# A change to a kernel

A Trainium2 kernel in Tile for eight cores. Each change is traced through the code before it is run; then its result is given, and at the end why.

## The inputs

From the reference program:

~~~python
kernel_name = 'mk_seq_postln_d1_jaxref_r4_8d1ddb'
~~~

The reference program's inputs, by name, type and shape, before any split over the cores:

~~~text
L0_attn_x: bfloat16 [4, 1024, 512]
L0_attn_Wq: bfloat16 [512, 1024]
L0_attn_Wk: bfloat16 [512, 256]
L0_attn_Wv: bfloat16 [512, 256]
L0_attn_Wo: bfloat16 [1024, 512]
L0_attn_lambda_q1: bfloat16 [32]
L0_attn_lambda_k1: bfloat16 [32]
L0_attn_lambda_q2: bfloat16 [32]
L0_attn_lambda_k2: bfloat16 [32]
L0_attn_gn_w: bfloat16 [1024]
L0_attn_gn_b: bfloat16 [1024]
L0_ffn_W_up: bfloat16 [2048, 512]
L0_ffn_W_gate: bfloat16 [2048, 512]
L0_ffn_W_down: bfloat16 [512, 2048]
~~~

## The kernel

This version passes the check below. Parts that the changes do not touch are left out, as marked.

~~~python
import math
import ml_dtypes
import numpy as np
import concourse.bass as bass
import concourse.tile as tile
from concourse import mybir
BF = mybir.dt.bfloat16
F32 = mybir.dt.float32
I32 = mybir.dt.int32
ACT = mybir.ActivationFunctionType
ALU = mybir.AluOpType
AX = mybir.AxisListType
ENG = mybir.EngineType
GROUP = [list(range(8))]
T = 1024
# ... lines 16 to 18 left out
def input_shard_spec():
    j = ("core_b", "hbm")
    r = ("core_a", "core_b", "hbm")
    return {
        "L0_attn_Wq": (None, j),
        "L0_attn_Wk": (None, j),
        "L0_attn_Wv": (None, j),
# ... lines 26 to 31 left out
def _tables():
    d = np.arange(128) % 32
    inv = 1.0 / 10000.0 ** ((d // 2) * 2 / 32.0)
    ang = inv[:, None] * np.arange(T)[None, :]
    cossin = np.concatenate([np.cos(ang), np.sin(ang)], axis=1)
    rot = np.zeros((128, 128), np.float32)
    for p in range(0, 128, 2):
        rot[p + 1, p] = -1.0
        rot[p, p + 1] = 1.0
    ident = np.eye(128, dtype=np.float32)
    blk = np.kron(np.eye(2), np.ones((64, 64))).astype(np.float32) / 64.0
    bf = ml_dtypes.bfloat16
    return cossin.astype(bf), np.concatenate([rot, ident], axis=1).astype(bf), blk
def kernel(tc, ins, outs):
    nc = tc.nc
    x = ins["L0_attn_x"]
    out = outs[0]
    cossin_np, rotid_np, blk_np = _tables()
    cs_d = nc.inline_tensor(cossin_np, name="cs_tab")
    ri_d = nc.inline_tensor(rotid_np, name="ri_tab")
    bo_d = nc.inline_tensor(blk_np, name="bo_tab")
    with (
        tc.tile_pool(name="const", bufs=1) as cp,
        tc.tile_pool(name="big", bufs=5) as bp,
# ... lines 56 to 103 stand in the diff
        neghalf = cp.tile([128, 2], F32, name="neghalf")
        nc.gpsimd.memset(neghalf[:], -0.5)
        onesf = cp.tile([128, 128], F32, name="onesf")
        nc.gpsimd.memset(onesf[:], 1.0 / (2048 * 512))
        one1 = cp.tile([128, 1], F32, name="one1")
        nc.gpsimd.memset(one1[:], 1.0)
        vaug = []
        for b in range(2):
            va = cp.tile([128, 8, 65], BF, name=f"va{b}")
            nc.gpsimd.memset(va[:, :, 64:65], 1.0)
            vaug.append(va)
        wk = cp.tile([128, 4, 2, 64], BF, name="wk")
        for c in range(2):
            nc.vector.tensor_copy(out=wk[:, :, c, :], in_=wk1[:])
        pwarm = psS.tile([128, 2, 512], F32, tag="S", name="pwarm")
# ... lines 119 to 137 stand in the diff
                else:
                    pp = psM.tile([128, 512], F32, tag="m", name=f"pp{b}{h}{blk}")
# ... lines 140 to 157 stand in the diff
                nc.tensor.matmul(pr, lhsT=rot, rhs=qs[:], start=True, stop=True)
# ... lines 159 to 204 stand in the diff
            nc.vector.tensor_reduce(out=tot[:], in_=W["allp"][:].rearrange("p r f -> p f r"), axis=AX.X, op=ALU.add)
            pw = psM.tile([128, 512], F32, tag="m", name="pw")
            nc.tensor.matmul(pw[:, 0:3], lhsT=onesf[:], rhs=tot[:], start=True, stop=True)
            sc = cp.tile([128, 3], F32, name="wsc")
            nc.vector.tensor_scalar(out=sc[:], in0=pw[:, 0:3], scalar1=1e-8, scalar2=None, op0=ALU.add)
            th = cp.tile([128, 2, 3], F32, name="wth")
            nc.vector.tensor_scalar(out=th[:, 0, :], in0=sc[:], scalar1=0.5, scalar2=None, op0=ALU.mult)
            nc.vector.tensor_scalar(out=th[:, 1, :], in0=sc[:], scalar1=-0.5, scalar2=None, op0=ALU.mult)
            ssum = cp.tile([128, 1], F32, name="ssum")
            nc.vector.tensor_tensor(out=ssum[:], in0=sc[:, 1:2], in1=sc[:, 2:3], op=ALU.mult)
# ... lines 215 to 222 stand in the diff
            tq = wnat[:, n, :]
            na, nb = (2, 4) if n < 2 else (4, 2)
            ws = W["wsend"][:, n * 1024 : (n + 1) * 1024].rearrange("p (k a c) -> p a k c", k=nb, a=na)
            ni = na // 2
            pt = psM.tile([128, ni, nb, 128], BF, tag="m", name=f"wtp{n}{half}")
            for i in range(ni):
                for k in range(nb):
                    s = ((half * ni + i) * nb + k) * 128
                    nc.tensor.transpose(pt[:, i, k, :], tq[:, s : s + 128], ident)
            nc.vector.tensor_copy(out=ws[:, half * ni : (half + 1) * ni, :, :], in_=pt[:])
        def ternary_send():
            wall = cp.tile([128, 8, 3072], BF, name="wall")
            with tc.collective(replica_groups=GROUP, shared_outs=[wall[:]], sems=1) as cc:
                (s0,) = cc.sems
                inc = cc.remote_dma_broadcast_einops(wall[:], W["wsend"][:], remote_sem=s0, repeat="R p f -> S p R f")
                cc.wait_inc(s0, inc, acquire=[wall[:]])
            W["wall"] = wall
        OTs = [bp.tile([128, 2, T], BF, tag="OT", bufs=2, name=f"OT{b}") for b in range(2)]
# ... lines 241 to 249 stand in the diff
        NS = len(steps)
        Stile, etile, accs = {}, {}, {}
        def scores(u):
            b, i, blk, j0, n = steps[u]
            qr = qk[b]
            S = [psS.tile([128, 2, 512], F32, tag="S", name=f"S{u}_{p}") for p in range(2)]
            for jj in range(n):
                j = j0 + jj
                for rg in range(4):
                    ps = slice(rg * 32, rg * 32 + 32)
                    nc.tensor.matmul(
                        S[rg // 2][:, rg % 2, jj * 128 : (jj + 1) * 128],
                        lhsT=qr[ps, 2, j * 128 : (j + 1) * 128],
                        rhs=qr[ps, blk, i * 128 : (i + 1) * 128],
                        start=True, stop=True, skip_group_check=True,
                    )
            Stile[u] = S
        def exps(u, p):
            b, i, blk, j0, n = steps[u]
            e = wp.tile([128, 2, 512], BF, tag="e", bufs=6, name=f"e{u}_{p}")
            nc.scalar.activation(out=e[:, :, 0 : n * 128], in_=Stile[u][p][:, :, 0 : n * 128], func=ACT.Exp, scale=SCALE)
            if j0 + n == i + 1:
                dg = e[:, :, (n - 1) * 128 : n * 128]
                nc.gpsimd.affine_select(out=dg, in_=dg, pattern=[[0, 2], [1, 128]], compare_op=ALU.is_ge, fill=0.0, base=0, channel_multiplier=-1)
            etile[u, p] = e
        def av(u, p):
            b, i, blk, j0, n = steps[u]
            if j0 == 0 and p == 0:
                accs[b, i, blk] = psM.tile([128, 4, 65], F32, tag="m", name=f"acc{b}{i}{blk}")
            acc = accs[b, i, blk]
            e = etile.pop((u, p))
            for jj in range(n):
                for m in range(2):
                    nc.tensor.matmul(
                        acc[:, 2 * p + m, :],
                        lhsT=e[:, m, jj * 128 : (jj + 1) * 128],
                        rhs=vaug[b][:, j0 + jj, :],
                        start=(j0 == 0 and jj == 0 and p == 0 and m == 0),
                        stop=(j0 + jj == i),
                        skip_group_check=True,
                    )
            if p == 1 and j0 + n == i + 1:
                finish_block(b, i, blk, acc)
        def finish_block(b, i, blk, acc):
            if blk == 0:
                Os[b, i] = wp.tile([128, 2, 128], BF, tag="O", bufs=3, name=f"O{b}{i}")
            O = Os[b, i]
            rl = rls[b][:, 2 * i + blk, :]
            nc.vector.reciprocal(out=rl, in_=acc[:, :, 64])
            nrm = wp.tile([128, 2, 2, 64], F32, tag="nrm", name=f"nrm{b}{i}{blk}")
            nc.vector.tensor_tensor(out=nrm[:].rearrange("p a m f -> p (a m) f"), in0=acc[:, :, 0:64], in1=rl[:, :, None].to_broadcast([128, 4, 64]), op=ALU.mult)
            nc.vector.scalar_tensor_tensor(
                out=O[:, blk, :].rearrange("p (a f) -> p a f", a=2),
                in0=nrm[:, :, 1, :], scalar=nlam[:, 0:1], in1=nrm[:, :, 0, :], op0=ALU.mult, op1=ALU.add,
            )
        def transpose_O(b, i):
            O, OT = Os.pop((b, i)), OTs[b]
            po = psM.tile([128, 2, 128], BF, tag="m", name=f"po{b}{i}")
# ... lines 308 to 316 stand in the diff
            nc.vector.tensor_reduce(out=ext[:, 0:1], in_=flat, axis=AX.X, op=ALU.min)
            nc.vector.tensor_reduce(out=ext[:, 1:2], in_=flat, axis=AX.X, op=ALU.max)
            nc.vector.tensor_scalar(out=ext[:, 0:1], in0=ext[:, 0:1], scalar1=RL_LO, scalar2=None, op0=ALU.is_lt)
            bad = cp.tile([128, 1], F32, name=f"bad{b}")
            nc.vector.scalar_tensor_tensor(out=bad[:], in0=ext[:, 1:2], scalar=RL_HI, in1=ext[:, 0:1], op0=ALU.is_gt, op1=ALU.add)
            pb = psM.tile([1, 1], F32, tag="m", name=f"pb{b}")
            nc.tensor.matmul(pb[:], lhsT=bad[:], rhs=one1[:], start=True, stop=True)
            flag = cp.tile([1, 1], I32, name=f"flag{b}")
            nc.vector.tensor_copy(out=flag[:], in_=pb[:])
            rv = nc.values_load(flag[0:1, 0:1], skip_runtime_bounds_check_because="only compared with zero")
            with tc.If(rv > 0):
                exact_attention(b)
        def exact_attention(b):
            qr, va, OT = qk[b], vaug[b], OTs[b]
            qflat = qr[:].rearrange("p c t -> p (c t)")
            OTflat = OT[:].rearrange("p c t -> p (c t)")
            sx = bp.tile([128, T], F32, tag="big", name=f"xs{b}")
            xe = bp.tile([128, 2, T], BF, tag="big", name=f"xe{b}")
            msk = bp.tile([128, 2 * T], F32, tag="big", name=f"xk{b}")
            mx = wp.tile([128, 1], F32, tag="xm", bufs=1, name=f"xm{b}")
            rl = wp.tile([128, 4], F32, tag="xrl", bufs=1, name=f"xrl{b}")
            nrm = wp.tile([128, 2, 2, 64], F32, tag="xn", bufs=1, name=f"xn{b}")
            O = wp.tile([128, 128], BF, tag="xO", bufs=1, name=f"xO{b}")
            qsel = wp.tile([128, 128], BF, tag="xq", bufs=1, name=f"xq{b}")
            nc.gpsimd.memset(msk[:], 0.0)
            nc.gpsimd.affine_select(out=msk[:], in_=msk[:], pattern=[[-1, 2 * T]], compare_op=ALU.is_ge, fill=-3.0e38, base=T, channel_multiplier=1)
            with tc.For_i(0, 2) as blk:
                with tc.For_i(0, 8) as i:
                    acc = psM.tile([128, 4, 65], F32, tag="m", name=f"xacc{b}")
                    nc.vector.tensor_copy(out=qsel[:], in_=qflat[:, bass.ds(blk * T + i * 128, 128)])
                    for rg in range(4):
                        ps = slice(rg * 32, rg * 32 + 32)
                        for h in range(2):
                            Sx = psM.tile([128, 512], F32, tag="m", name=f"xS{b}{rg}{h}")
                            nc.tensor.matmul(Sx[:], lhsT=qsel[ps, :], rhs=qr[ps, 2, h * 512 : (h + 1) * 512], start=True, stop=True)
                            nc.vector.tensor_tensor(out=sx[:, h * 512 : (h + 1) * 512], in0=Sx[:], in1=msk[:, bass.ds(T - i * 128 + h * 512, 512)], op=ALU.add)
                        nc.vector.tensor_reduce(out=mx[:], in_=sx[:], axis=AX.X, op=ALU.max)
                        nc.vector.tensor_scalar(out=sx[:], in0=sx[:], scalar1=mx[:, 0:1], scalar2=None, op0=ALU.subtract)
                        nc.scalar.activation(out=xe[:, 0, :], in_=sx[:], func=ACT.Exp, scale=SCALE)
                        pt = psM.tile([128, 8, 128], BF, tag="m", name=f"xp{b}{rg}")
                        for j in range(8):
                            nc.tensor.transpose(pt[:, j, :], xe[:, 0, j * 128 : (j + 1) * 128], ident)
                        nc.vector.tensor_copy(out=xe[:, 1, :], in_=pt[:].rearrange("p a b -> p (a b)"))
                        for j in range(8):
                            nc.tensor.matmul(acc[:, rg, :], lhsT=xe[:, 1, j * 128 : (j + 1) * 128], rhs=va[:, j, :], start=(rg == 0 and j == 0), stop=(j == 7), skip_group_check=True)
                    nc.vector.reciprocal(out=rl[:], in_=acc[:, :, 64])
                    nc.vector.tensor_tensor(out=nrm[:].rearrange("p a m f -> p (a m) f"), in0=acc[:, :, 0:64], in1=rl[:, :, None].to_broadcast([128, 4, 64]), op=ALU.mult)
                    nc.vector.scalar_tensor_tensor(
                        out=O[:].rearrange("p (a f) -> p a f", a=2),
                        in0=nrm[:, :, 1, :], scalar=nlam[:, 0:1], in1=nrm[:, :, 0, :], op0=ALU.mult, op1=ALU.add,
                    )
                    po = psM.tile([128, 128], BF, tag="m", name=f"xpo{b}")
                    nc.tensor.transpose(po[:], O[:], ident)
                    nc.vector.tensor_copy(out=OTflat[:, bass.ds(blk * T + i * 128, 128)], in_=po[:])
            for q in range(2):
                for blk in range(2):
                    nc.vector.bn_stats(out=bst[b][:, blk, q, :], in_=OT[:, blk, q * 512 : (q + 1) * 512])
        def group_norm_send(b):
            OT = OTs[b]
            mv = cp.tile([128, 2, 2], F32, name=f"mv{b}")
            for blk in range(2):
                nc.vector.bn_aggr(out=mv[:, blk, :], in_=bst[b][:, blk, :, :].rearrange("p a b -> p (a b)"))
            sq = cp.tile([128, 2, 1], F32, name=f"sq{b}")
            nc.vector.tensor_tensor(out=sq[:], in0=mv[:, :, 0:1], in1=mv[:, :, 0:1], op=ALU.mult)
            nc.vector.tensor_tensor(out=mv[:, :, 1:2], in0=mv[:, :, 1:2], in1=sq[:], op=ALU.add)
            pg = psM.tile([128, 512], F32, tag="m", name=f"pg{b}")
            nc.tensor.matmul(pg[:, 0:4], lhsT=bones[:], rhs=mv[:].rearrange("p a b -> p (a b)"), start=True, stop=True)
            gs = cp.tile([128, 2, 2], F32, name=f"gs{b}")
            nc.vector.tensor_copy(out=gs[:].rearrange("p a b -> p (a b)"), in_=pg[:, 0:4])
            gv = cp.tile([128, 2], F32, name=f"gv{b}")
            nc.vector.tensor_tensor(out=gv[:], in0=gs[:, :, 0], in1=gs[:, :, 0], op=ALU.mult)
            nc.vector.tensor_tensor(out=gv[:], in0=gs[:, :, 1], in1=gv[:], op=ALU.subtract)
            nc.vector.tensor_scalar(out=gv[:], in0=gv[:], scalar1=1e-5, scalar2=None, op0=ALU.add)
            nc.gpsimd.tensor_tensor(out=gv[:], in0=gv[:], in1=neghalf[:], op=ALU.pow)
            ga = cp.tile([128, 2], F32, name=f"ga{b}")
            nc.vector.tensor_tensor(out=ga[:], in0=gv[:], in1=gn08[:, 0, :], op=ALU.mult)
            gc = cp.tile([128, 2], F32, name=f"gc{b}")
            nc.vector.tensor_tensor(out=gc[:], in0=gs[:, :, 0], in1=ga[:], op=ALU.mult)
            nc.vector.tensor_tensor(out=gc[:], in0=gn08[:, 1, :], in1=gc[:], op=ALU.subtract)
            snd = bp.tile([128, 8, 256], BF, tag="snd", bufs=2, name=f"snd{b}")
            for blk in range(2):
                nc.vector.tensor_scalar(
                    out=snd[:, :, blk * 128 : (blk + 1) * 128],
                    in0=OT[:, blk, :].rearrange("p (r t) -> p r t", r=8),
                    scalar1=ga[:, blk : blk + 1], scalar2=gc[:, blk : blk + 1], op0=ALU.mult, op1=ALU.add,
                )
            rcv = cp.tile([128, 8, 256], BF, name=f"rcv{b}")
            col = tc.collective(replica_groups=GROUP, shared_outs=[rcv[:]], sems=1)
            cc = col.__enter__()
            (s0,) = cc.sems
            inc = cc.remote_dma_broadcast_einops(rcv[:], snd[:], remote_sem=s0, rearrange="R p S f -> S p R f")
            rcvs[b] = rcv
            def arrive():
                cc.wait_inc(s0, inc, acquire=[rcv[:]])
                col.__exit__(None, None, None)
            return arrive
        rcvs = {}
        def layernorm(u, o, nm):
            st = wp.tile([128, 6], F32, tag="lnst", name=f"lnst{nm}")
            nc.vector.bn_stats(out=st[:], in_=u)
            mv = wp.tile([128, 2], F32, tag="lnmv", name=f"lnmv{nm}")
            nc.vector.bn_aggr(out=mv[:], in_=st[:])
            rs = wp.tile([128, 1], F32, tag="lnrs", name=f"lnrs{nm}")
            nc.vector.tensor_scalar(out=rs[:], in0=mv[:, 1:2], scalar1=1e-5, scalar2=None, op0=ALU.add)
            nc.gpsimd.tensor_tensor(out=rs[:], in0=rs[:], in1=neghalf[:, 0:1], op=ALU.pow)
            nc.vector.tensor_scalar(out=o, in0=u, scalar1=mv[:, 0:1], scalar2=rs[:, 0:1], op0=ALU.subtract, op1=ALU.mult)
        class Ffn:
            def __init__(self, b):
                self.b = b
                self.x1 = cp.tile([128, 2, 512], BF, name=f"x1{b}")
                self.x1T = cp.tile([128, 4, 256], BF, name=f"x1T{b}")
                self.hid = None
                self.y2 = cp.tile([128, 2, 512], BF, name=f"y2{b}")
# ... lines 430 to 435 stand in the diff
                    s, blk = g * 4 + k // 2, k % 2
                    nc.tensor.matmul(self.py[:], lhsT=rcv[:, s, blk * 128 : (blk + 1) * 128], rhs=wo[:, k, :], start=(k == 0), stop=(k == 7))
                if half == 1:
                    u = wp.tile([128, 512], F32, tag="u", name=f"u{b}{g}")
                    nc.vector.tensor_tensor(out=u[:], in0=self.py[:], in1=xres[:, 2 * g + b, :], op=ALU.add)
                    layernorm(u[:], self.x1[:, g, :], f"a{b}{g}")
            def pose(self, g):
                b = self.b
                pt = psM.tile([128, 4, 128], BF, tag="m", name=f"px{b}{g}")
                for k in range(4):
                    nc.tensor.transpose(pt[:, k, :], self.x1[:, g, k * 128 : (k + 1) * 128], ident)
                nc.vector.tensor_copy(out=self.x1T[:, :, g * 128 : (g + 1) * 128], in_=pt[:])
            def expert(self, r, eb, dense):
                b, wall, th_ = self.b, W["wall"], W["th"]
                if self.hid is None:
                    self.hid = bp.tile([128, 16, 256], BF, tag="big", name=f"hid{b}")
                nb = 2 if dense else 1
                N = nb * 256
                if dense:
                    pu = psS.tile([128, 2, 512], F32, tag="S", name=f"pu{b}{r}")
                else:
                    pu = psM.tile([128, 2, 256], F32, tag="m", name=f"pu{b}{r}{eb}")
                for w in range(2):
                    for q in range(nb):
                        for k in range(4):
                            o = w * 1024 + k * 256 + (eb + q) * 128
                            nc.tensor.matmul(
                                pu[:, w, q * 256 : (q + 1) * 256], lhsT=wall[:, r, o : o + 128], rhs=self.x1T[:, k, :],
                                start=(k == 0 and (dense or w == 0) and (q == 0)), stop=(k == 3), skip_group_check=True,
                            )
                th = wp.tile([128, 512], F32, tag="th", name=f"th{b}{r}{eb}")
                nc.scalar.activation(out=th[:, 0:N], in_=pu[:, 0, :], func=ACT.Tanh, scale=th_[:, 0, 0:1])
                ug = wp.tile([128, 512], F32, tag="ug", name=f"ug{b}{r}{eb}")
                nc.vector.scalar_tensor_tensor(out=ug[:, 0:N], in0=th[:, 0:N], scalar=1.0, in1=pu[:, 0, :], op0=ALU.add, op1=ALU.mult)
                nc.vector.tensor_tensor(out=self.hid[:, 2 * r + eb : 2 * r + eb + nb, :].rearrange("p a t -> p (a t)"), in0=ug[:, 0:N], in1=pu[:, 1, :], op=ALU.mult)
            def down(self, g, quarter):
                b, wall = self.b, W["wall"]
                if quarter == 0:
                    self.pd = psM.tile([128, 512], F32, tag="m", name=f"pd{b}{g}")
                for k in range(4 * quarter, 4 * quarter + 4):
                    nc.tensor.matmul(self.pd[:], lhsT=self.hid[:, k, g * 128 : (g + 1) * 128], rhs=wall[:, k // 2, 2048 + (k % 2) * 512 : 2048 + (k % 2) * 512 + 512], start=(k == 0), stop=(k == 15))
                if quarter == 3:
                    z = wp.tile([128, 512], F32, tag="u", name=f"z{b}{g}")
                    nc.vector.scalar_tensor_tensor(out=z[:], in0=self.pd[:], scalar=W["ssum"][:, 0:1], in1=self.x1[:, g, :], op0=ALU.mult, op1=ALU.add)
                    layernorm(z[:], self.y2[:, g, :], f"b{b}{g}")
            def gather_out(self, g):
                oall = bp.tile([128, 8, 512], BF, tag="big", name=f"oall{self.b}{g}")
                col = tc.collective(replica_groups=GROUP, shared_outs=[oall[:]], sems=1)
                cc = col.__enter__()
                (s0,) = cc.sems
                inc = cc.remote_dma_broadcast_einops(oall[:], self.y2[:, g, :], remote_sem=s0, repeat="R p f -> S p R f")
                def store():
                    cc.wait_inc(s0, inc, acquire=[oall[:]])
# ... lines 489 to 576 stand in the diff
            ffn1.expert(r, 0, True)
        for g in range(2):
            for q in range(4):
                ffn1.down(g, q)
            ffn1.gather_out(g)()
~~~

## The check

Each version is built for the chip and then run in the instruction-level simulator with its race detector on. The run must end, and the outputs must be finite and agree with the reference within bounds. A version can fail by a data race, a semaphore race, a deadlock, NaN or inf, wrong values, a read of memory that it has not written, or a refusal by the build. The simulator fills memory that was never written with NaN and refuses most reads of bytes that still belong to an earlier tile. Tile gives a tile its slot at its first write; tiles of one tag take their slots in the order in which the code first writes them, while other ready work may be reordered; a deadlock over slots is found when the kernel is built.

## Change 1, to the kernel above

~~~diff
--- before.py
+++ after.py
@@ -56,48 +56,50 @@
         tc.tile_pool(name="work", bufs=2) as wp,
         tc.tile_pool(name="psS", bufs=3, space=bass.MemoryType.PSUM) as psS,
         tc.tile_pool(name="psM", bufs=2, space=bass.MemoryType.PSUM) as psM,
-        tc.manual_schedule(engines={ENG.PE, ENG.Activation, ENG.Pool}),
+        tc.manual_schedule(engines={ENG.PE, ENG.Activation, ENG.Pool, ENG.DVE}),
     ):
         pid = nc.sync.partition_id()
+        xt = [bp.tile([128, 8, 512], BF, tag="big", name=f"x{b}") for b in range(2)]
+        xsrc = [x[bass.ds((pid // 4) * 2 + b, 1), :, :].rearrange("o (n p) d -> p (o n) d", p=128) for b in range(2)]
+        cs_src = cs_d[:, :].rearrange("p (c t) -> p c t", c=2)
         rotid = cp.tile([128, 256], BF, name="rotid")
-        nc.scalar.dma_start(out=rotid[:], in_=ri_d[:, :])
         rot = rotid[:, 0:128]
         ident = rotid[:, 128:256]
-        xt = [bp.tile([128, 8, 512], BF, tag="big", name="x0"), None]
-        def load_x(b):
-            src = x[bass.ds((pid // 4) * 2 + b, 1), :, :].rearrange("o (n p) d -> p (o n) d", p=128)
-            for h in range(4):
-                nc.sync.dma_start(out=xt[b][:, 2 * h : 2 * h + 2, :], in_=src[:, 2 * h : 2 * h + 2, :])
         wk1 = cp.tile([128, 4, 64], BF, name="wk1")
-        nc.scalar.dma_start(out=wk1[:], in_=ins["L0_attn_Wk"][:, :].rearrange("(k p) f -> p k f", p=128))
         wq = cp.tile([128, 4, 256], BF, name="wq")
-        nc.scalar.dma_start(out=wq[:], in_=ins["L0_attn_Wq"][:, :].rearrange("(k p) f -> p k f", p=128))
-        load_x(0)
+        wv = cp.tile([128, 4, 64], BF, name="wv")
         cs = cp.tile([128, 2, T], BF, name="cs")
-        for h in range(2):
-            nc.sync.dma_start(out=cs[:, :, h * 512 : (h + 1) * 512], in_=cs_d[:, :].rearrange("p (c t) -> p c t", c=2)[:, :, h * 512 : (h + 1) * 512])
-        wv = cp.tile([128, 4, 64], BF, name="wv")
-        nc.sync.dma_start(out=wv[:], in_=ins["L0_attn_Wv"][:, :].rearrange("(k p) f -> p k f", p=128))
         wnat = bp.tile([128, 4, 1024], BF, tag="big", name="wnat")
         wu_n = wnat[:, 0, :].rearrange("p (n d) -> p n d", n=2)
         wg_n = wnat[:, 1, :].rearrange("p (n d) -> p n d", n=2)
         wd_n = wnat[:, 2, :].rearrange("p (n d) -> p n d", n=4)
+        lam4 = cp.tile([128, 4, 32], BF, name="lam4")
+        gnwb = cp.tile([128, 2, 2], BF, name="gnwb")
+        bones = cp.tile([128, 128], F32, name="bones")
+        wo = cp.tile([128, 8, 512], BF, name="wo")
+        xres = cp.tile([128, 4, 512], BF, name="xres")
+        nc.scalar.dma_start(out=rotid[:], in_=ri_d[:, :])
+        nc.scalar.dma_start(out=wk1[:], in_=ins["L0_attn_Wk"][:, :].rearrange("(k p) f -> p k f", p=128))
+        nc.scalar.dma_start(out=wq[:], in_=ins["L0_attn_Wq"][:, :].rearrange("(k p) f -> p k f", p=128))
+        def load_x(b, n0):
+            for n in range(n0, n0 + 4, 2):
+                nc.sync.dma_start(out=xt[b][:, n : n + 2, :], in_=xsrc[b][:, n : n + 2, :])
+        load_x(0, 0)
+        nc.sync.dma_start(out=cs[:, :, 0:512], in_=cs_src[:, :, 0:512])
+        nc.sync.dma_start(out=wv[:], in_=ins["L0_attn_Wv"][:, :].rearrange("(k p) f -> p k f", p=128))
+        load_x(0, 4)
+        nc.sync.dma_start(out=cs[:, :, 512:T], in_=cs_src[:, :, 512:T])
+        for n, k in enumerate(("q1", "k1", "q2", "k2")):
+            nc.sync.dma_start(out=lam4[:, n, :], in_=ins["L0_attn_lambda_" + k][None, :].to_broadcast([128, 32]))
         nc.sync.dma_start(out=wu_n, in_=ins["L0_ffn_W_up"][:, :].rearrange("(n p) d -> p n d", p=128))
         nc.sync.dma_start(out=wg_n, in_=ins["L0_ffn_W_gate"][:, :].rearrange("(n p) d -> p n d", p=128))
         nc.sync.dma_start(out=wd_n, in_=ins["L0_ffn_W_down"][:, :].rearrange("(n p) e -> p n e", p=128))
-        lam4 = cp.tile([128, 4, 32], BF, name="lam4")
-        for n, k in enumerate(("q1", "k1", "q2", "k2")):
-            nc.sync.dma_start(out=lam4[:, n, :], in_=ins["L0_attn_lambda_" + k][None, :].to_broadcast([128, 32]))
-        xt[1] = bp.tile([128, 8, 512], BF, tag="big", name="x1")
-        load_x(1)
-        gnwb = cp.tile([128, 2, 2], BF, name="gnwb")
+        load_x(1, 0)
+        load_x(1, 4)
         nc.sync.dma_start(out=gnwb[:, 0, :], in_=ins["L0_attn_gn_w"][:].rearrange("(b p) -> p b", p=128))
         nc.sync.dma_start(out=gnwb[:, 1, :], in_=ins["L0_attn_gn_b"][:].rearrange("(b p) -> p b", p=128))
-        bones = cp.tile([128, 128], F32, name="bones")
         nc.sync.dma_start(out=bones[:], in_=bo_d[:, :])
-        wo = cp.tile([128, 8, 512], BF, name="wo")
         nc.sync.dma_start(out=wo[:], in_=ins["L0_attn_Wo"][:, :].rearrange("(k p) d -> p k d", p=128))
-        xres = cp.tile([128, 4, 512], BF, name="xres")
         nc.sync.dma_start(out=xres[:], in_=x[:, bass.ds(pid * 128, 128), :].rearrange("b p d -> p b d"))
         warm = cp.tile([128, 512], BF, name="warm")
         nc.vector.memset(warm[:], 0.0)
@@ -119,19 +121,23 @@
         for n in range(10):
             nc.tensor.matmul(pwarm[:, n % 2, :], lhsT=warm[:, 0:128], rhs=warm[:], start=True, stop=True)
         qk = [cp.tile([128, 3, T], BF, name=f"qr{b}") for b in range(2)]
-        def project_units(b, dense):
-            xT = bp.tile([128, 4, T], BF, tag="big", name=f"xT{b}")
-            qr, va = qk[b], vaug[b]
-            state = {}
-            def xpose(n):
+        class Project:
+            def __init__(self, b):
+                self.b = b
+                self.xT = bp.tile([128, 4, T], BF, tag="big", name=f"xT{b}")
+                self.state = {}
+            def xpose(self, n, act=False):
+                b = self.b
                 pt = psM.tile([128, 4, 128], BF, tag="m", name=f"pt{b}_{n}")
                 for k in range(4):
                     nc.tensor.transpose(pt[:, k, :], xt[b][:, n, k * 128 : (k + 1) * 128], ident)
-                if dense and n % 2:
-                    nc.scalar.copy(out=xT[:, :, n * 128 : (n + 1) * 128], in_=pt[:])
+                dst = self.xT[:, :, n * 128 : (n + 1) * 128]
+                if act:
+                    nc.scalar.copy(out=dst, in_=pt[:])
                 else:
-                    nc.vector.tensor_copy(out=xT[:, :, n * 128 : (n + 1) * 128], in_=pt[:])
-            def proj(h, blk):
+                    nc.vector.tensor_copy(out=dst, in_=pt[:])
+            def proj(self, h, blk, dense=False):
+                b = self.b
                 if dense:
                     pp = psS.tile([128, 2, 512], F32, tag="S", name=f"pp{b}{h}{blk}")
                     dst, rdst = pp[:, 0, :], pp[:, 1, :]
@@ -140,18 +146,19 @@
                     dst, rdst = pp[:], None
                 for k in range(4):
                     w = wk[:, k, :, :] if blk == 2 else wq[:, k, blk * 128 : (blk + 1) * 128]
-                    nc.tensor.matmul(dst, lhsT=w, rhs=xT[:, k, h * 512 : (h + 1) * 512], start=(k == 0), stop=(k == 3))
+                    nc.tensor.matmul(dst, lhsT=w, rhs=self.xT[:, k, h * 512 : (h + 1) * 512], start=(k == 0), stop=(k == 3))
                 qs = wp.tile([128, 512], BF, tag="qs", bufs=3, name=f"qs{b}{h}{blk}")
                 if dense:
                     nc.scalar.copy(out=qs[:], in_=dst)
                 else:
                     nc.vector.tensor_copy(out=qs[:], in_=dst)
                 t1 = wp.tile([128, 512], BF, tag="t1", name=f"t1{b}{h}{blk}")
-                eng = nc.vector if dense else nc.gpsimd
+                eng = nc.vector if b == 0 else nc.gpsimd
                 eng.tensor_tensor(out=t1[:], in0=qs[:], in1=cs[:, 0, h * 512 : h * 512 + 512], op=ALU.mult)
-                state[h, blk] = (qs, t1, rdst)
-            def rope(h, blk):
-                qs, t1, pr = state.pop((h, blk))
+                self.state[h, blk] = (qs, t1, rdst)
+            def rope(self, h, blk):
+                b, qr = self.b, qk[self.b]
+                qs, t1, pr = self.state.pop((h, blk))
                 if pr is None:
                     prt = psM.tile([128, 512], F32, tag="m", name=f"pr{b}{h}{blk}")
                     pr = prt[:]
@@ -159,46 +166,43 @@
                 t2 = wp.tile([128, 512], BF, tag="t2", name=f"t2{b}{h}{blk}")
                 nc.vector.tensor_tensor(out=t2[:], in0=pr, in1=cs[:, 1, h * 512 : h * 512 + 512], op=ALU.mult)
                 nc.vector.tensor_tensor(out=qr[:, blk, h * 512 : (h + 1) * 512], in0=t1[:], in1=t2[:], op=ALU.add)
-            def vproj(half):
-                if half == 0:
-                    state["pv"] = psM.tile([128, 8, 64], F32, tag="m", name=f"pv{b}")
-                pv = state["pv"]
-                for n in range(4 * half, 4 * half + 4):
+            def vproj(self, h):
+                b = self.b
+                pv = psM.tile([128, 4, 64], F32, tag="m", name=f"pv{b}{h}")
+                for n in range(4):
                     for k in range(4):
-                        nc.tensor.matmul(pv[:, n, :], lhsT=xT[:, k, n * 128 : (n + 1) * 128], rhs=wv[:, k, :], start=(n == 0 and k == 0), stop=(k == 3), skip_group_check=True)
-                if half == 1:
-                    nc.vector.tensor_copy(out=va[:, :, 0:64], in_=pv[:])
-            def vboth():
-                vproj(0)
-                vproj(1)
-            order = [lambda n=n: xpose(n) for n in range(4)]
-            seq = [(h, blk) for h in range(2) for blk in (2, 0, 1)]
-            for n, (h, blk) in enumerate(seq):
-                if n == 1:
-                    order += [lambda n=n: xpose(n) for n in range(4, 8)] if not dense else []
-                order.append(lambda h=h, blk=blk: proj(h, blk))
-                if n >= 1:
-                    order.append(lambda p=seq[n - 1]: rope(*p))
-                if dense and n < 3:
-                    for m in ((4, 5), (6,), (7,))[n]:
-                        order.append(lambda m=m: xpose(m))
-                if n == 3:
-                    order.append(vboth)
-            order.append(lambda p=seq[-1]: rope(*p))
-            return order
+                        nc.tensor.matmul(pv[:, n, :], lhsT=self.xT[:, k, (4 * h + n) * 128 : (4 * h + n + 1) * 128], rhs=wv[:, k, :], start=(n == 0 and k == 0), stop=(k == 3), skip_group_check=True)
+                nc.vector.tensor_copy(out=vaug[b][:, 4 * h : 4 * h + 4, 0:64], in_=pv[:])
+            def half_dense(self, h):
+                for n in range(4):
+                    self.xpose(4 * h + n, act=n % 2 == 1)
+                self.proj(h, 2, True)
+                self.proj(h, 0, True)
+                self.rope(h, 2)
+                self.proj(h, 1, True)
+                self.rope(h, 0)
+                self.vproj(h)
+                self.rope(h, 1)
+            def half_units(self, h):
+                u = [lambda n=n: self.xpose(4 * h + n) for n in range(4)]
+                u.append(lambda: self.proj(h, 2))
+                u.append(lambda: self.vproj(h))
+                u.append(lambda: self.rope(h, 2))
+                u.append(lambda: self.proj(h, 0))
+                u.append(lambda: self.rope(h, 0))
+                u.append(lambda: self.proj(h, 1))
+                u.append(lambda: self.rope(h, 1))
+                return u
         W = {}
-        def ternary_abs():
-            part = cp.tile([128, 3], F32, name="wpart")
-            for n in range(3):
-                nc.scalar.activation(out=wnat[:, 3, :], in_=wnat[:, n, :], func=ACT.Abs, accum_out=part[:, n : n + 1])
-            W["part"] = part
+        W["part"] = cp.tile([128, 3], F32, name="wpart")
+        def ternary_abs(n):
+            nc.scalar.activation(out=wnat[:, 3, :], in_=wnat[:, n, :], func=ACT.Abs, accum_out=W["part"][:, n : n + 1])
         def ternary_gather():
             allp = cp.tile([128, 8, 3], F32, name="allp")
             with tc.collective(replica_groups=GROUP, shared_outs=[allp[:]], sems=1) as cc:
                 (s0,) = cc.sems
                 inc = cc.remote_dma_broadcast_einops(allp[:], W["part"][:], remote_sem=s0, repeat="R p f -> S p R f")
-                W["pend"] = lambda: cc.wait_inc(s0, inc, acquire=[allp[:]])
-                W["pend"]()
+                cc.wait_inc(s0, inc, acquire=[allp[:]])
             W["allp"] = allp
         def ternary_scale():
             tot = cp.tile([128, 3], F32, name="wtot")
@@ -215,8 +219,9 @@
             nc.vector.tensor_tensor(out=ssum[:], in0=ssum[:], in1=th[:, 0, 0:1], op=ALU.mult)
             W["th"], W["ssum"] = th, ssum
             W["wsend"] = bp.tile([128, 3072], BF, tag="big", name="wsend")
-        def ternary_quant(n):
-            w, c, th = wnat[:, n, :], wnat[:, 3, :], W["th"]
+        def ternary_quant(n, half):
+            sl = slice(half * 512, half * 512 + 512)
+            w, c, th = wnat[:, n, sl], wnat[:, 3, sl], W["th"]
             nc.vector.tensor_scalar(out=c, in0=w, scalar1=th[:, 1, n : n + 1], scalar2=None, op0=ALU.is_lt)
             nc.vector.scalar_tensor_tensor(out=w, in0=w, scalar=th[:, 0, n : n + 1], in1=c, op0=ALU.is_gt, op1=ALU.subtract)
         def ternary_pose(n, half):
@@ -241,9 +246,10 @@
         bst = [cp.tile([128, 2, 2, 6], F32, name=f"bst{b}") for b in range(2)]
         rls = [cp.tile([128, 16, 4], F32, name=f"rl{b}") for b in range(2)]
         Os = {}
+        seen = [set(), set()]
         steps = []
         for b in range(2):
-            for i in range(8):
+            for i in (range(8), (4, 5, 6, 7, 3, 2, 1, 0))[b]:
                 for blk in range(2):
                     for j0 in range(0, i + 1, 4):
                         steps.append((b, i, blk, j0, min(4, i + 1 - j0)))
@@ -308,9 +314,11 @@
             for blk in range(2):
                 nc.tensor.transpose(po[:, blk, :], O[:, blk, :], ident)
             nc.vector.tensor_copy(out=OT[:, :, i * 128 : (i + 1) * 128], in_=po[:])
-            if i % 4 == 3:
+            seen[b].add(i)
+            q = i // 4
+            if all(4 * q + r in seen[b] for r in range(4)):
                 for blk in range(2):
-                    nc.vector.bn_stats(out=bst[b][:, blk, i // 4, :], in_=OT[:, blk, (i - 3) * 128 : (i + 1) * 128])
+                    nc.vector.bn_stats(out=bst[b][:, blk, q, :], in_=OT[:, blk, q * 512 : (q + 1) * 512])
         def guard(b):
             ext = cp.tile([128, 2], F32, name=f"ext{b}")
             flat = rls[b][:].rearrange("p a m -> p (a m)")
@@ -430,6 +438,7 @@
                 self.oall = {}
             def wo_half(self, g, half):
                 b, rcv = self.b, rcvs[self.b]
+                W["open"] = half == 0
                 if half == 0:
                     self.py = psM.tile([128, 512], F32, tag="m", name=f"py{b}{g}")
                 for k in range(4 * half, 4 * half + 4):
@@ -489,88 +498,106 @@
                     col.__exit__(None, None, None)
                     nc.sync.dma_start(out=out[2 * g + self.b, :, :].rearrange("(r p) d -> p r d", p=128), in_=oall[:])
                 return store
-        p0 = project_units(0, True)
-        for f in p0:
-            f()
+        P0, P1 = Project(0), Project(1)
+        P0.half_dense(0)
         lprod = cp.tile([128, 2, 32], F32, name="lprod")
-        nc.vector.tensor_tensor(out=lprod[:], in0=lam4[:, 0:4:2, :], in1=lam4[:, 1:4:2, :], op=ALU.mult)
         lsum = cp.tile([128, 2], F32, name="lsum")
-        nc.vector.tensor_reduce(out=lsum[:], in_=lprod[:], axis=AX.X, op=ALU.add)
         lexp = cp.tile([128, 2], F32, name="lexp")
-        nc.scalar.activation(out=lexp[:], in_=lsum[:], func=ACT.Exp)
         nlam = cp.tile([128, 1], F32, name="nlam")
-        nc.vector.tensor_tensor(out=nlam[:], in0=lexp[:, 1:2], in1=lexp[:, 0:1], op=ALU.subtract)
-        nc.vector.tensor_scalar(out=nlam[:], in0=nlam[:], scalar1=-0.2, scalar2=None, op0=ALU.add)
         gn08 = cp.tile([128, 2, 2], F32, name="gn08")
-        nc.vector.tensor_scalar(out=gn08[:], in0=gnwb[:], scalar1=0.8, scalar2=None, op0=ALU.mult)
-        ternary_abs()
+        def lambdas():
+            nc.vector.tensor_tensor(out=lprod[:], in0=lam4[:, 0:4:2, :], in1=lam4[:, 1:4:2, :], op=ALU.mult)
+            nc.vector.tensor_reduce(out=lsum[:], in_=lprod[:], axis=AX.X, op=ALU.add)
+            nc.scalar.activation(out=lexp[:], in_=lsum[:], func=ACT.Exp)
+            nc.vector.tensor_tensor(out=nlam[:], in0=lexp[:, 1:2], in1=lexp[:, 0:1], op=ALU.subtract)
+            nc.vector.tensor_scalar(out=nlam[:], in0=nlam[:], scalar1=-0.2, scalar2=None, op0=ALU.add)
         ffn0, ffn1 = Ffn(0), Ffn(1)
-        fill = []
+        fill = [(0, f) for f in P0.half_units(1)]
+        body = P1.half_units(0) + P1.half_units(1)
+        tern = [ternary_scale]
+        for n in range(3):
+            for h in range(2):
+                tern.append(lambda n=n, h=h: ternary_quant(n, h))
+            for h in range(2):
+                tern.append(lambda n=n, h=h: ternary_pose(n, h))
+        tern.append(ternary_send)
+        mix = []
+        bi = ti = 0
+        while bi < len(body) or ti < len(tern):
+            if ti * len(body) <= bi * len(tern) and ti < len(tern):
+                mix.append(tern[ti])
+                ti += 1
+            else:
+                mix.append(body[bi])
+                bi += 1
+        fill += [(8, f) for f in mix]
+        late = []
+        def pop(u):
+            for q in (fill,) if W.get("open") else (late, fill):
+                if q and q[0][0] <= u:
+                    q.pop(0)[1]()
+                    return True
+            return False
+        def ends_block(st):
+            return st[3] + st[4] == st[1] + 1
         scores(0)
-        pending = {}
+        arrive = [None, None]
         for u in range(NS):
             b, i, blk, j0, n = steps[u]
             exps(u, 0)
             exps(u, 1)
-            if u == 1:
+            if u == 0:
+                lambdas()
+            if 1 <= u <= 3:
+                ternary_abs(u - 1)
+            if u == 5:
                 ternary_gather()
-                p1 = project_units(1, False)
-                fill += p1[:4]
-                fill += [ternary_scale]
-                rest = [lambda n=n, h=h: ternary_pose(n, h) for n in range(3) for h in range(2)]
-                quant = [lambda n=n: ternary_quant(n) for n in range(3)]
-                mid = []
-                for q in range(3):
-                    mid += [quant[q], rest[2 * q], rest[2 * q + 1]]
-                mid.append(ternary_send)
-                body = p1[4:]
-                while body or mid:
-                    if body:
-                        fill.append(body.pop(0))
-                    if mid:
-                        fill.append(mid.pop(0))
+            if u == 20:
+                nc.vector.tensor_scalar(out=gn08[:], in0=gnwb[:], scalar1=0.8, scalar2=None, op0=ALU.mult)
             if u + 1 < NS:
                 scores(u + 1)
+            if u < 24:
+                pop(u)
+            elif late:
+                pop(u)
             if u > 0:
                 av(u - 1, 1)
-                pb, pi, pblk, pj0, pn = steps[u - 1]
-                if pblk == 1 and pj0 + pn == pi + 1:
-                    fill.insert(0, lambda pb=pb, pi=pi: transpose_O(pb, pi))
-            if u == 27:
+                pb, pi, pblk = steps[u - 1][:3]
+                if pblk == 1 and ends_block(steps[u - 1]):
+                    late.append((u + 1, lambda pb=pb, pi=pi: transpose_O(pb, pi)))
+            if u == 26:
+                assert not late and not fill
                 guard(0)
-                pending[0] = group_norm_send(0)
+                arrive[0] = group_norm_send(0)
             if u == 30:
-                pending.pop(0)()
-                for g in range(2):
-                    fill += [lambda g=g, h=h: ffn0.wo_half(g, h) for h in range(2)]
-                fill += [lambda: ffn0.pose(0), lambda: ffn0.pose(1)]
-                fill += [lambda r=r, e=e: ffn0.expert(r, e, False) for r in range(8) for e in range(2)]
-            left = 24 - u if u < 24 else 1
-            take = max(1, -(-len(fill) // max(1, left))) if u < 24 else 1
-            for _ in range(take):
-                if fill:
-                    fill.pop(0)()
+                arrive[0]()
+                fill += [(0, lambda g=g, h=h: ffn0.wo_half(g, h)) for g in range(2) for h in range(2)]
+                fill += [(0, lambda: ffn0.pose(0)), (0, lambda: ffn0.pose(1))]
+                fill += [(0, lambda r=r, e=e: ffn0.expert(r, e, False)) for r in range(8) for e in range(2)]
+            if u < 24 or (u < NS - 8 and fill):
+                pop(u)
+                if u < 24:
+                    lim = 6 if u <= 6 else 22
+                    while len([f for f in fill if f[0] <= u]) > max(0, 2 * (lim - u)):
+                        pop(u)
             av(u, 0)
         av(NS - 1, 1)
-        transpose_O(1, 7)
-        for f in fill[:2]:
-            f()
-        fill = fill[2:]
+        while late:
+            pop(NS)
+        transpose_O(1, 0)
         guard(1)
-        arrive1 = group_norm_send(1)
-        for f in fill:
-            f()
+        arrive[1] = group_norm_send(1)
+        while fill:
+            pop(NS)
         for g in range(2):
             for q in range(4):
                 ffn0.down(g, q)
-        arrive1()
+        arrive[1]()
         for g in range(2):
             for h in range(2):
                 ffn1.wo_half(g, h)
-        st00 = ffn0.gather_out(0)
-        st00()
-        st01 = ffn0.gather_out(1)
-        st01()
+        ffn0.gather_out(0)()
+        ffn0.gather_out(1)()
         ffn1.pose(0)
         ffn1.pose(1)
         for r in range(8):
~~~

### Trace

1. The hunks, in order.
- Hunk 1: `ENG.DVE` joins `tc.manual_schedule`. The `xt`, `xsrc`, `cs_src`, `wv`, `lam4`, `gnwb`, `bones`, `wo` and `xres` declarations move up. The sync loads are reordered: x0 in two halves interleaved with `cs`, and lambda loads before `wnat`.
- Hunks 2 to 4: `project_units` becomes class `Project`. `pv` becomes [128,4,64] per half, `t1` goes to the vector engine for b=0, and `ternary_abs(n)` is split.
- Hunk 5: `ternary_quant(n, half)` works on 512 columns.
- Hunks 6 and 7: batch 1 runs blocks 4,5,6,7,3,2,1,0, and `seen` decides when `bn_stats` runs.
- Hunk 8: `W["open"]` is set in `wo_half`.
- Hunk 9: the main loop has a new list `late`, the guard at u=26, an `assert`, and a new tail.

2. Loads and tag `big` (5 slots). First writes in code order are x0, wnat, x1, xT0, which take four slots without waiting. `self.xT` of `Project(1)` is declared early but takes a slot only at its first `xpose`; that is the fifth. Does `wsend` then find a slot? It is first written in `ternary_pose(0,0)`, behind `P1.xpose(0)`. The last accessor of x0 is `P0.xpose(7)`, which is in the earlier `fill` entries. x0 is therefore released by earlier code, and this closes.

3. The step numbers. For b=0, i=0..3 gives 2 steps each (u 0..7) and i=4..7 gives 4 each (u 8..23). For b=1, i=4..7 takes u 24..39 and i=3,2,1,0 takes u 40..47. So NS=48.

4. Is `qk[0]` half 1 ready in time? `fill` starts with 11 units of time 0. Two pops per step leave 9 after u=0, and a `late` transposition takes some later pops. At u=6, `lim=6` makes the limit 0, so the `while` drains all 11. `scores(8)`, the first with i=4, is called at u=7. `scores(7)` needs only columns below 512, written by `half_dense(0)`. `vaug[0]` rows 4 and up are first read at step 9. All closed.

5. Is batch 1 ready? `mix` holds 22 body units and 14 ternary units, all of time 8. At u=22 the limit is `2*(22-22)=0`, so all have been issued. `scores(24)` is called at u=23. Inside `mix`, `ternary_scale` comes first and reads `W["allp"]`, set by `ternary_gather()` at u=5. `ternary_abs` ran at u=1..3 and wrote all three columns of `W["part"]`. Closed.

6. Does `assert not late and not fill` at u=26 fire in the build? Step 23 ends block (0,7,1). At u=24, `av(23,1)` is followed by `late.append((25, ...))`. At u=25, `elif late: pop(u)` issues it. At u=26, step 25 is (1,4,blk 0), so nothing is appended. `fill` has been empty since u=22. The assert holds, and `OTs[0]` is complete before `group_norm_send(0)`.

7. Can the `while` spin? `pop` returns False only if no list head is eligible. `fill` is in time order, so a nonzero eligible count means an eligible head. `W["open"]` first becomes set at u=30. No spin.

8. Tag `m` (two banks) at the guard. `exact_attention` holds `acc` and needs one more bank for `Sx`, `pt` or `po`. Is a main-loop `acc` open at u=26? Step 25 has j0=4, n=1, i=4, so `av(25,1)` calls `finish_block` earlier in that iteration. `av(26,0)` comes after the guard, so both banks are free. Tag `big` there: x0, x1, wnat, both xT and `wsend` have no later accessor, leaving room for three.

9. Tag `m` with an open `py`. At u=30, `av(29,1)` ends its block, `wo_half(0,0)` takes a bank and `av(30,0)` takes the other. At u=31 nothing allocates before `wo_half(0,1)`. At u=32, `av(31,1)` appends a transposition of time 33, `wo_half(1,0)` opens, and `av(32,0)` takes the other bank. At u=33 `late` is eligible, and a `po` here would want a third bank. `for q in (fill,) if W.get("open")` forces `wo_half(1,1)` first, and only then does the lower pop issue the transposition. The poses follow at u=34 and 35, then one expert from u=36, each evacuated inside its unit. From u=40 `fill` is left alone (`u < NS - 8`), and `open` is False. No third holder.

10. Tag `S` (three two-bank slots). In `half_dense` at most two `pp` are live: proj 2, proj 0, rope 2, proj 1, rope 0, rope 1. In the loop both `exps(u, *)` precede `scores(u + 1)` in code. Tag `t1` (two): proj 2, proj 0, then rope 2 frees one before proj 1. Tag `qs` (three) is looser. Closed.

11. Vector work in program order: can it close a cycle? PE, ACT and Pool were already in code order. Every vector instruction depends on earlier code, on loads, or on `allp`. `ternary_scale` at u=8 can stall the vector queue until all cores have sent, but what each send waits for, such as that core's ACT sums from u=1..3 and its own loads, comes earlier in the code. No cycle. `lambdas()` at u=0 waits for `lam4`, then one ACT `Exp`; `nlam` is written before `av(0,1)` reaches `finish_block` at u=1.

12. `vproj(h)`. The only `start` is at n=0, k=0. By the Trainium skill's PSUM page a `first_mm` clears the bits of the whole bank on the quadrants written, so n=1..3 overwrite at k=0 and add afterwards. The bank is read once, after 16 matmuls. Output `[:, 4h:4h+4, 0:64]` matches [128,4,64], and column 64 keeps its memset.

13. `ternary_quant` by halves. `ternary_pose` reads `s = ((half*ni+i)*nb+k)*128`. ni*nb=4 for both (2,4) and (4,2), so half 1 starts at 512, and both quant halves precede both poses. The values are as before.

14. `seen`. For b=1, transposition order 4,5,6,7 triggers q=1 after 7; 3,2,1,0 triggers q=0 after 0, issued by `transpose_O(1, 0)` in the tail. The block ending at step 45 is appended at u=46 and popped at u=47, so nothing is lost. `bst` is complete before `guard(1)`, and `rls[1]` has all 16 rows. Each q fires once.

15. `t1` on the vector engine for b=0 takes two bf16 SBUF inputs from partition 0: one quadrant, so the vector page's hang clause does not apply. GpSimd for b=1 reads only `qs` and `cs` in SBUF, never PSUM. `gn08` is written at u=20 and read at u=26.

16. Collectives. `ternary_send` closes by u=22. `group_norm_send(0)` is open from u=26 to 30 with none inside. The second is open until `arrive[1]()`, with only experts and `down` inside. `gather_out` calls follow singly. At `guard(1)`, `hid0` plus three tiles use four of the five `big` slots; `hid1` comes later.

17. Weighing. No step leaves a fault. The riskiest new access is the transposition due at u=33, with `py` and an accumulator filling both `m` banks; the `W.get("open")` line orders it after the bank is freed. The build assert holds by count. The remaining doubt is the vector engine's manual order around the `If` and loops, which no printed line contradicts. The forecast is a pass.

Verdict before the run: it passes the check (chance of passing: 86 in 100).

### Result

The version passed the check.

## Why change 1 passed

A near version deadlocked:

~~~text
concourse.bass_interp.DeadlockException: Deadlock detected!
Tile po15_2043 (needed by I-2044, InstMatmult from kernel.py::315) is waiting for a slot of tag 'm' of pool 'psM' (bufs=2); all of that tag's slots are held by acc160_2010, py01_2005.
If the tiles on a line above must be live at the same time, raise bufs= for their tag or give some of them another tag.
Core 0, ins I-2045, InstMatmult from kernel.py::315 deadlocked waiting for instruction I-2044, InstMatmult from kernel.py::315 to start in instruction I-2045
Core 0, ins I-2046, InstTensorCopy from kernel.py::316 deadlocked waiting for instruction I-2045, InstMatmult from kernel.py::315 to complete in instruction I-2046
[cut]
~~~

From that version to this one:

~~~diff
--- before.py
+++ after.py
@@ -439,4 +439,5 @@
             def wo_half(self, g, half):
                 b, rcv = self.b, rcvs[self.b]
+                W["open"] = half == 0
                 if half == 0:
                     self.py = psM.tile([128, 512], F32, tag="m", name=f"py{b}{g}")
@@ -533,5 +534,5 @@
         late = []
         def pop(u):
-            for q in (late, fill):
+            for q in (fill,) if W.get("open") else (late, fill):
                 if q and q[0][0] <= u:
                     q.pop(0)[1]()
@@ -577,6 +578,6 @@
                 pop(u)
                 if u < 24:
-                    left = 2 * (23 - u) + 2
-                    while len([f for f in fill if f[0] <= u]) > left:
+                    lim = 6 if u <= 6 else 22
+                    while len([f for f in fill if f[0] <= u]) > max(0, 2 * (lim - u)):
                         pop(u)
             av(u, 0)
~~~

Tag `m` of `psM` has two slots, and Wo's accumulator `py` spans two calls of `wo_half`, so it stays live from one step to the next. At u=32 `av(31,1)` finishes block (1,5,1) and the loop appends `transpose_O(1, 5)` to `late` with time 33. The lower `pop` then issues `wo_half(1, 0)`, which opens py01, and `av(32, 0)` opens acc160. Both slots are held.

At u=33 `late` is not empty, so the upper `pop` runs before `av(32,1)`. With the near version's `for q in (late, fill):` it issues the transposition first. That is the message: po15 waits while the slots are held by acc160, py01. The code that would free either comes after the transposition in TensorE's program order, which `tc.manual_schedule` keeps, so no slot is ever freed.

Here `W["open"] = half == 0` is True, and `(fill,) if W.get("open") else (late, fill)` issues `wo_half(1, 1)` instead. Its last matmul and the add into `u` release py01 and it sets `open` to False, so the lower `pop` at u=33 may issue the transposition with one slot free. The deciding rule comes from the code and the message: at most two live `m` tiles, in the order in which the code first writes them. The `lim` lines act only below u=24 and play no part in this deadlock: they have all of `fill` issued by u=22, before `scores(24)` at u=23, where the near version's bound still allowed four units to remain.

On a chip. No chip run of this version is shown, and a pass in the simulator leaves that open.

The trace in hindsight. The forecast was right. Step 9 decided it: py at u=32 and acc160 beside it are exactly the holders that the near run's message shows, and the `W.get("open")` line at u=33 is the cure.

Step 4 is false in "the `while` drains all 11": the ordinary pops take all eleven, two at u=0, 1, 2 and 4, one at u=3 and 5, and the last at the upper `pop` of u=6, so the `while` takes none. The conclusion, all issued before `scores(8)` at u=7, stands.

The pass settles step 17's doubt about the vector engine's manual order for the checker.

To carry over. When fill-in work is popped between the steps of a manually scheduled loop, list for each step every tile of a shared tag that stays live across pops, and, where they fill the tag's slots, check that one of them is closed before another unit asks for a slot.
